# A change to a kernel

A Trainium2 kernel in raw Bass. Each change is traced through the code before it is run; then its result is given, and at the end why.

## The inputs

The reference program's inputs, by name, type and shape:

~~~text
x: float32 [2048, 512]
adj: float32 [2048, 2048]
L0_gnn_adj_scaling_factor: float32 []
L0_gnn_weight: float32 [512, 512]
L0_gnn_wgt_alpha: float32 []
L0_gnn_act_alpha: float32 []
L0_gnn_act_alpha2: float32 []
L0_ffn_gate_w: float32 [512, 8]
L0_ffn_w1: float32 [8, 512, 2048]
L0_ffn_w2: float32 [8, 2048, 512]
~~~

## The kernel

This version passes the check below. Parts that the changes do not touch are left out, as marked.

~~~python
from contextlib import ExitStack
import concourse.bass as bass
from concourse import mybir
P = 128
T, D, E, F, CAP = 2048, 512, 8, 2048, 640
NT = T // P
KD = D // P
NF = F // P
FC = 4
NC = NF // FC
HALF = CAP // 2
SLOT_TILES = [P, P, HALF - 2 * P]
NSEG = len(SLOT_TILES)
MAX_OVER = T // (HALF + 1)
NPT = E + MAX_OVER + 2
COLS = E * 2 * NSEG
WIDTHS = list(range(256, HALF, 8)) + [HALF]
ITEM = NT * P
RING = 4
PIECES = 4
PIECE = ITEM // PIECES
MAGIC = 12582912.0
EPS = 1e-5
ACT_N = 15.0
WGT_N = 7.0
STEP_A = 4
HEAD = RING - 1
HEAD_LAG = 5
CODE_MAX = 4095.0
KEEP_AT = [5, 6, 8]
ALU = mybir.AluOpType
ACT = mybir.ActivationFunctionType
AX = mybir.AxisListType.X
F32 = mybir.dt.float32
F32R = mybir.dt.float32r
BF16 = mybir.dt.bfloat16
I32 = mybir.dt.int32
class Chain:
    def __init__(self, engine, sem):
        self.engine, self.sem, self.n, self.base = engine, sem, 0, 0
    def done(self, ins):
        ins.then_inc(self.sem, 1)
        self.n += 1
    def wait(self):
        self.engine.wait_ge(self.sem, self.base + self.n)
    def then(self, ins):
        self.done(ins)
        self.wait()
def wait_apart(engine, sem, value, tick):
    engine.wait_ge(sem, value)
    engine.sem_inc(tick, 1)
def gnn_moe_kernel(nc, x_in, adj_in, w_in, scal_in, gate_in, experts_in, out, x1_rows):
    with ExitStack() as ctx:
        def sb(name, shape, dt):
            return ctx.enter_context(nc.sbuf_tensor(name, shape, dt))
        def psum(name):
            return ctx.enter_context(nc.psum_tensor(name, [P, 512], F32))
        def sem(name):
            return ctx.enter_context(nc.semaphore(name))
        raw = sb("raw", [P, RING, ITEM], F32)
        hi = sb("hi", [P, RING, ITEM], F32R)
        lo = sb("lo", [P, RING, ITEM], F32R)
        x = sb("x", [P, NT, D], F32)
        S = sb("S", [P, NT, D], F32R)
        fr = sb("fr", [P, 8 * 512], F32R)
        fb = sb("fb", [P, 3 * NSEG * D + KD * HALF + P - SLOT_TILES[-1]], F32)
        wq = fr[:, 0:KD * D].rearrange("p (k n) -> p k n", k=KD)
        qT_hi = fr[:, 2048:3072].rearrange("p (b n) -> p b n", b=2)
        qT_lo = fr[:, 3072:4096].rearrange("p (b n) -> p b n", b=2)
        wraw = fb[:, 0:KD * D].rearrange("p (k n) -> p k n", k=KD)
        q = fb[:, 2048:3072].rearrange("p (b n) -> p b n", b=2)
        sup = fb[:, 3072:4096].rearrange("p (b n) -> p b n", b=2)
        xn1 = fb[:, 4096:4608]
        xn_head = fb[:, 2048:2048 + HEAD * D].rearrange("p (t n) -> p t n", t=HEAD)
        xn1T = fb[:, 4608:5120].rearrange("p (k n) -> p k n", k=KD)
        r_hot = S[:, 0:4, :].rearrange("p a b -> p (a b)").rearrange("p (t r) -> p t r", t=NT)
        payload = S[:, 4:9, :].rearrange("p a b -> p (a b)")[:, 0:NT * 3 * COLS] \
            .rearrange("p (t j c) -> p t j c", t=NT, j=3)
        col_hot = fb[:, 2048:2048 + NT * COLS].rearrange("p (t c) -> p t c", t=NT)
        xT_hi = fr[:, 0:KD * HALF].rearrange("p (k n) -> p k n", k=KD)
        xT_lo = fr[:, KD * HALF:2 * KD * HALF].rearrange("p (k n) -> p k n", k=KD)
        h_hi = fr[:, 8 * HALF:10 * HALF].rearrange("p (b n) -> p b n", b=2)
        h_lo = fr[:, 10 * HALF:12 * HALF].rearrange("p (b n) -> p b n", b=2)
        seg = NSEG * D
        xg = fb[:, 0:seg].rearrange("p (c n) -> p c n", c=NSEG)
        xres = fb[:, seg:2 * seg].rearrange("p (c n) -> p c n", c=NSEG)
        xn2 = fb[:, 2 * seg:3 * seg].rearrange("p (c n) -> p c n", c=NSEG)
        yT_flat = fb[:, 3 * seg:]
        yT = yT_flat[:, 0:KD * HALF].rearrange("p (k n) -> p k n", k=KD)
        ident = sb("ident", [P, P], F32)
        tri = sb("tri", [P, P], BF16)
        ones_b = sb("ones_b", [P, P], BF16)
        mean_w = sb("mean_w", [P, P], F32)
        scal = sb("scal", [P, 5], F32)
# ... lines 95 to 108 left out
        iota_r = sb("iota_r", [P, P], F32)
        rev_i = sb("rev_i", [P, NT], I32)
        tok1 = sb("tok1", [P, NT], F32)
        lgs = sb("lgs", [P, NT, E], F32)
        ex = sb("ex", [P, NT, E], F32)
        key = sb("key", [P, NT, E], F32)
        mask = sb("mask", [P, NT, E], BF16)
        rev_e = sb("rev_e", [P, E], F32)
        small = sb("small", [P, 11, NT], F32)
        cnt = sb("cnt", [P, 6, E], F32)
        over = sb("over", [P, MAX_OVER, E], F32)
        over2 = sb("over2", [P, MAX_OVER, E], F32)
        tab = sb("tab", [P, 4, NPT], F32)
        tab_i = sb("tab_i", [P, 4, NPT], I32)
        empty = sb("empty", [P, COLS], F32)
        slot_idx = sb("slot_idx", [P, COLS], I32)
        slot_p = sb("slot_p", [P, COLS], F32)
        idx_g = sb("idx_g", [P, NSEG], I32)
        idx_s = sb("idx_s", [P, NSEG], I32)
        p_g = sb("p_g", [P, NSEG], F32)
        p_s = sb("p_s", [P, NSEG], F32)
        row_acc = [psum("row_acc0"), psum("row_acc1")]
        y_acc = [psum(f"y_acc{k}") for k in range(KD)]
        tp = [psum("tp0"), psum("tp1")]
        logit_cols = y_acc[0][:, 0:(NT + 1) * E].rearrange("p (t e) -> p t e", t=NT + 1)
        logits = logit_cols[:, 1:NT + 1, :]
        prefix = y_acc[1][:, 0:NT * E]
        tok_ps = y_acc[2][:, 0:COLS]
        prob_ps = row_acc[0][:, 0:2 * COLS]
        counts_ps = y_acc[3][:, 0:E]
        stat_ps = y_acc[3][:, 16:18]
        inv_asf, k_x, k_w, k_sup, k_sq, k_out, eps_c, neg_magic, w_mean, w_scale = (
            con[:, i:i + 1] for i in range(10))
        small_in = sem("small_in")
        w_in_sem = sem("w_in_sem")
        x_in_sem = [sem(f"x_in{g}") for g in range(4)]
        raw_in = [sem(f"raw_in{s}") for s in range(RING)]
        hi_ready = sem("hi_ready")
        lo_ready = sem("lo_ready")
        consts = sem("consts")
        chain_s = sem("vec_chain")
        achain_s = sem("act_chain")
# ... lines 151 to 172 left out
        gate_done = sem("gate_done")
        rows_out = sem("rows_out")
        shift_ready = sem("shift_ready")
        exp_ready = sem("exp_ready")
        mask_ready = sem("mask_ready")
        pos_ready = sem("pos_ready")
        tok_ready = sem("tok_ready")
        prob_ready = sem("prob_ready")
        r_hot_ready = sem("r_hot_ready")
        tok_done = sem("tok_done")
        idx_ready = sem("idx_ready")
        counts_done = sem("counts_done")
        prob_done = sem("prob_done")
# ... lines 186 to 206 left out
        def piece(buf, slot, j):
            return buf[:, slot, j * PIECE:(j + 1) * PIECE]
        def first_items(t):
            k = t - 2
            if 0 <= k < HEAD * PIECES:
                return [(k % HEAD, k // HEAD)]
            return [(HEAD, k - HEAD * PIECES)] if HEAD * PIECES <= k < RING * PIECES else []
        def ring_work(s):
            if s < 3 * FC:
                return [(2 + s // 2, (0, 1) if s % 2 == 0 else (2, 3))]
            return {12: [(8, (0, 1, 2))], 13: [(8, (3,)), (9, (0,))], 14: [(9, (1, 2))], 15: [(9, (3,))]}[s]
        block = ctx.enter_context(nc.Block())
        @block.sync
        def _(sp):
# ... lines 221 to 230 left out
            with sp.Fori(1, NT // RING) as g:
                for s in range(RING):
                    sp.wait_ge(hi_ready, PIECES * (RING * g + s - RING + 1))
                    sp.wait_ge(lo_ready, PIECES * (RING * g + s - RING + 1))
                    sp.dma_start(raw[:, s, :], adj_in[bass.ds(RING * g + s, 1)].rearrange("a p n -> (a p) n")).then_inc(raw_in[s], 16)
            def load_pass(p, e):
                for i in range(2 * NC):
                    first = NT + 8 * p + i - RING + 1
                    sp.wait_ge(hi_ready, PIECES * first)
                    sp.wait_ge(lo_ready, PIECES * first)
                    sp.dma_start(raw[:, i % RING, :], experts_in[bass.ds(e * (2 * NC) + i, 1)].rearrange("a p n -> (a p) n")) \
                        .then_inc(raw_in[i % RING], 16)
            with sp.Fori(0, E) as p:
                load_pass(p, p)
# ... lines 245 to 251 left out
        def _(pool):
# ... lines 253 to 270 left out
            def gather_dma(c, n):
                nc.gpsimd.indirect_dma_start(
                    out=xg[0:n, c, :], out_offset=None, in_=x1_rows[:, :],
                    in_offset=bass.IndirectOffsetOnAxis(ap=idx_g[0:n, c:c + 1], axis=0),
                    bounds_check=T - 1, oob_is_err=False).then_inc(gathered[c], 16)
            with pool.Fori(0, NT) as t:
                pool.wait_ge(x1_ready, t + 1)
                src = x[:, bass.ds(t, 1), :].rearrange("p a n -> p (a n)")
                pool.dma_start(x1_rows[bass.ds(t * P, P), :], src).then_inc(rows_out, 16)
                pool.dma_start(out[bass.ds(t * P, P), :], src).then_inc(rows_out, 16)
            pool.wait_ge(rows_out, 32 * NT)
            pool.wait_ge(idx_ready, 1)
# ... lines 283 to 290 left out
            def gather(p, c):
                n = SLOT_TILES[c]
                col = pool.value_load(tab_i[0:1, 1, bass.ds(p, 1)], min_val=0, max_val=COLS - NSEG)
                nc.gpsimd.tensor_copy(idx_g[:, c:c + 1], slot_idx[:, bass.ds(col + c, 1)]).then_inc(staged, 1)
                nc.gpsimd.tensor_copy(p_g[:, c:c + 1], slot_p[:, bass.ds(col + c, 1)]).then_inc(staged, 1)
                wait_apart(pool, staged, 2 * NSEG * p + 2 * (c + 1), pool_tick)
                gather_dma(c, n)
            def scatter(done, c):
                n = SLOT_TILES[c]
                wait_apart(pool, fin_ready[c], done, pool_tick)
                nc.gpsimd.indirect_dma_start(
                    out=out[:, :], out_offset=bass.IndirectOffsetOnAxis(ap=idx_s[0:n, c:c + 1], axis=0),
                    in_=xres[0:n, c, :], in_offset=None,
                    bounds_check=T - 1, oob_is_err=False).then_inc(scattered[c], 16)
            def rotate(p, c):
                nc.gpsimd.tensor_copy(idx_s[:, c:c + 1], idx_g[:, c:c + 1]).then_inc(rotated, 1)
                nc.gpsimd.tensor_copy(p_s[:, c:c + 1], p_g[:, c:c + 1]).then_inc(rotated, 1)
                wait_apart(pool, rotated, 2 * NSEG * p + 2 * (c + 1), pool_tick)
            def gather_next(p, c):
                with pool.If(p + 1 < n_pass):
                    wait_apart(pool, rows_kept, NSEG * p + c + 1, pool_tick)
                    gather(p + 1, c)
                    pool.nop()
# ... lines 314 to 329 left out
        def _(act):
            ch = Chain(act, achain_s)
            def split_hi(n_ready, slot, j, scale=None):
                if j == 0:
                    act.wait_ge(raw_in[slot], n_ready)
                nc.scalar.activation(piece(hi, slot, j), piece(raw, slot, j), ACT.Copy if scale is None else
                                     ACT.Identity, scale=1.0 if scale is None else scale).then_inc(hi_ready, 1)
            def row_stats(g):
                act.wait_ge(var_ready, g + 1)
                nc.scalar.activation(sd[:], mv[:, :, 1], ACT.Sqrt, bias=eps_c).then_inc(sd_ready, 1)
# ... lines 340 to 344 left out
            for t in range(NT + 2):
# ... lines 346 to 367 left out
                if t % STEP_A == 2 and t + 2 < NT:
                    row_stats((t + 2) // STEP_A)
            def xn1T_copy(step, b):
                act.wait_ge(tp_full, NT + step)
                nc.scalar.activation(xn1T, tp[b][:].rearrange("p (k n) -> p k n", k=KD), ACT.Copy) \
                    .then_inc(xn1T_ready, 1)
            def sd_rows(t):
                act.wait_ge(var_ready, NT // STEP_A + t + 1)
                nc.scalar.activation(sd[:, 0:1], mv[:, 0, 1:2], ACT.Sqrt, bias=eps_c).then_inc(sd_ready, 1)
            def group_b(g, last):
                for j in range(RING):
                    t = RING * g + j
                    slot = (j + 3) % RING
                    turn = g if j < 1 else g + 1
                    if not (last and j == 3):
                        act.wait_ge(acc_full, NT + t)
                        for i in range(PIECES):
                            split_hi(16 * (turn + 1), slot, i, None if last and j >= 1 else inv_asf)
                    xn1T_copy(t, (j - 1) % 2)
                    sd_rows(t)
            def next_item(slot):
                for i in range(PIECES):
                    split_hi(32, slot, i, inv_asf)
            act.wait_ge(acc_full, NT + HEAD)
            next_item(0)
            act.wait_ge(var_ready, NT // STEP_A + HEAD)
            nc.scalar.activation(sd[:, 0:HEAD], mv[:, 0:HEAD, 1], ACT.Sqrt, bias=eps_c).then_inc(sd_ready, HEAD)
            next_item(1)
            for step in range(1, HEAD + 1):
                xn1T_copy(step, (step - 1) % 2)
            sd_rows(HEAD)
            next_item(2)
            with act.Fori(1, 3) as g:
                group_b(g, False)
            group_b(3, True)
            xn1T_copy(NT, 1)
            act.wait_ge(shift_ready, 1)
            nc.scalar.activation(ex[:], lgs[:], ACT.Exp).then_inc(exp_ready, 1)
            def ln_rows(p):
                act.wait_ge(ln_var, p + 1)
                nc.scalar.activation(sd[:, 0:NSEG], mv[:, 0:NSEG, 1], ACT.Sqrt, bias=eps_c).then_inc(ln_sd, 1)
            def xT_copy(p, k):
                act.wait_ge(xt_full, KD * p + k + 1)
                nc.scalar.activation(xT_hi[:, k, :], tp[(k + 1) % 2][:, 0:HALF], ACT.Copy).then_inc(xt_hi, 1)
            def ln_out(p, cs):
                for c in cs:
                    n = SLOT_TILES[c]
                    act.wait_ge(ln_aff, p + 1)
                    nc.scalar.activation(xn2[0:n, c, :], xg[0:n, c, :], ACT.Identity, scale=rs[0:n, c, 0:1],
                                         bias=rs[0:n, c, 3:4]).then_inc(xn2_ready, 1)
# ... lines 418 to 423 left out
            with act.Fori(0, n_pass) as p:
                with act.If(p > 0):
                    act.wait_ge(y_done, NF * p)
                    for k in range(2):
                        nc.scalar.activation(yT[:, k, :], y_acc[k][:, 0:HALF], ACT.Copy).then_inc(yt_act, 1)
                with act.Else():
                    act.nop()
# ... lines 431 to 436 left out
                    def pieces():
                        for item, js in ring_work(s):
                            for j in js:
                                split_hi(16 * (4 + 2 * p + item // RING + 1), item % RING, j)
# ... lines 441 to 467 left out
            for k in range(2):
                nc.scalar.activation(yT[:, k, :], y_acc[k][:, 0:HALF], ACT.Copy).then_inc(yt_act, 1)
        @block.vector
        def _(dve):
            ch = Chain(dve, chain_s)
            v = nc.vector
            def split_lo(done, slot, j, scale=None):
                dve.wait_ge(hi_ready, done + j + 1)
                a, b = piece(raw, slot, j), piece(hi, slot, j).bitcast(F32)
                if scale is None:
                    v.tensor_tensor(piece(lo, slot, j), a, b, ALU.subtract).then_inc(lo_ready, 1)
                else:
                    v.scalar_tensor_tensor(out=piece(lo, slot, j), in0=a, scalar=scale, in1=b, op0=ALU.mult,
                                           op1=ALU.subtract).then_inc(lo_ready, 1)
            def rsqrt(r, var, n, dev):
                root, tmp = r[:, 0:n, 0], r[:, 0:n, 1]
                ch.then(v.reciprocal(root, dev[:, 0:n]))
                ch.then(v.scalar_tensor_tensor(out=tmp, in0=var, scalar=EPS, in1=root, op0=ALU.add, op1=ALU.mult))
                ch.then(v.scalar_tensor_tensor(out=tmp, in0=tmp, scalar=-0.5, in1=root, op0=ALU.mult, op1=ALU.mult))
                ch.then(v.scalar_tensor_tensor(out=root, in0=tmp, scalar=1.5, in1=root, op0=ALU.add, op1=ALU.mult))
# ... lines 488 to 512 left out
            def tile_stats(t):
                g, j = t // STEP_A, t % STEP_A
                if j == 0:
                    dve.wait_ge(x_in_sem[g], 16)
                ch.done(v.bn_stats(bn[:, j, :], x[:, t, :]))
                if j == STEP_A - 1:
                    ch.wait()
                    for i in range(STEP_A):
                        last = v.bn_aggr(mv[:, i, :], bn[:, i, :])
                        if i < STEP_A - 1:
                            ch.done(last)
                    last.then_inc(var_ready, 1)
            def row_scales(g):
                dve.wait_ge(var_ready, g + 1)
                ch.wait()
                dve.wait_ge(sd_ready, g + 2 if g else 1)
                a = aff[:, g % 2]
                rsqrt(a, mv[:, :, 1], STEP_A, sd)
                ch.then(v.tensor_scalar(a[:, :, 2], a[:, :, 0], k_x, None, ALU.mult))
                v.scalar_tensor_tensor(out=a[:, :, 3], in0=mv[:, :, 0], scalar=-1.0, in1=a[:, :, 2],
                                       op0=ALU.mult, op1=ALU.mult).then_inc(aff_ready, 1)
# ... lines 534 to 552 left out
            ch.then(v.tensor_scalar(wraw, wraw, WGT_N, -WGT_N, ALU.min, ALU.max))
            v.tensor_scalar(wq, wraw, MAGIC, MAGIC, ALU.add, ALU.subtract).then_inc(wq_ready, 1)
            for t in range(NT + 3):
                nxt = STEP_A * (t // STEP_A + 1)
# ... lines 557 to 562 left out
                if 1 <= t <= NT:
                    dve.wait_ge(qT_hi_ready, t)
                    with dve.If(need > 0):
                        v.scalar_tensor_tensor(out=qT_lo[:, (t - 1) % 2, :], in0=tp[(t - 1) % 2][:], scalar=-MAGIC,
                                               in1=qT_hi[:, (t - 1) % 2, :].bitcast(F32), op0=ALU.add,
                                               op1=ALU.subtract).then_inc(tp_free, 1)
                    with dve.Else():
                        dve.sem_inc(tp_free, 1)
# ... lines 571 to 581 left out
            def x1_row(t):
                return x[:, bass.ds(t, 1), :].rearrange("p a n -> p (a n)")
            def post(t, acc):
                dve.wait_ge(acc_full, NT + t + 1)
                xt = x1_row(t)
                v.scalar_tensor_tensor(out=xt, in0=acc[:], scalar=k_out, in1=xt, op0=ALU.mult,
                                       op1=ALU.add).then_inc(x1_ready, 1)
                wait_apart(dve, x1_ready, t + 1, vec_tick)
                ch.done(v.bn_stats(bn[:, 0, :], xt))
                wait_apart(dve, chain_s, ch.base + ch.n, vec_tick)
                v.bn_aggr(mv[:, 0, :], bn[:, 0, :]).then_inc(var_ready, 1)
                dve.wait_ge(var_ready, 4 + t + 1)
                dve.wait_ge(sd_ready, 5 + t + 1)
                rsqrt(rs, mv[:, 0:1, 1], 1, sd)
                if t is not HEAD:
                    dve.wait_ge(tp_full, NT + t)
                v.tensor_scalar(xn1, xt, mv[:, 0, 0:1], rs[:, 0, 0:1], ALU.subtract, ALU.mult) \
                    .then_inc(xn1_ready, 1)
            def group_b(g, last):
                for j in range(4):
                    t = 4 * g + j
                    if not (last and j == 3):
                        for i in range(PIECES):
                            split_lo(PIECES * (t + 3), (j + 3) % RING, i, None if last and j >= 1 else inv_asf)
                    post(t, row_acc[j % 2])
            def next_item(item):
                for i in range(PIECES):
                    split_lo(PIECES * item, item % RING, i, inv_asf)
            next_item(RING)
            dve.wait_ge(acc_full, NT + HEAD)
            for t in range(HEAD):
                v.scalar_tensor_tensor(out=x[:, t, :], in0=y_acc[1 + t][:], scalar=k_out, in1=x[:, t, :],
                                       op0=ALU.mult, op1=ALU.add).then_inc(x1_ready, 1)
            for t in range(HEAD):
                dve.wait_ge(x1_ready, t + 1)
                ch.done(v.bn_stats(bn[:, t, :], x[:, t, :]))
            ch.wait()
            for t in range(HEAD):
                v.bn_aggr(mv[:, t, :], bn[:, t, :]).then_inc(var_ready, 1)
            dve.wait_ge(var_ready, 4 + HEAD)
            dve.wait_ge(sd_ready, 5 + HEAD)
            rsqrt(rs, mv[:, 0:HEAD, 1], HEAD, sd)
            for t in range(HEAD):
                v.tensor_scalar(xn_head[:, t, :], x[:, t, :], mv[:, t, 0:1], rs[:, t, 0:1], ALU.subtract,
                                ALU.mult).then_inc(xn1_ready, 1)
            next_item(RING + 1)
            post(HEAD, row_acc[HEAD % 2])
            next_item(RING + 2)
            per_group = 4 * 5
            start = ch.n
            with dve.Fori(1, 3) as g:
                ch.base, ch.n = (g - 1) * per_group, start
                group_b(g, False)
                assert ch.n == start + per_group, (ch.n - start)
            ch.base, ch.n = 0, start + 2 * per_group
            group_b(3, True)
            dve.wait_ge(consts, 1)
            ch.then(v.tensor_scalar(rev_e[:], iota_r[:, 0:E], -1.0, float(E), ALU.mult, ALU.add))
            dve.wait_ge(gate_done, NT)
            def sm(i):
                return small[:, i, :]
            def over_e(a, n=E):
                return a.unsqueeze(2).to_broadcast([P, NT, n])
            mx, km, tot, prob, pos, half, pp, cf, rr, kc, big = (sm(i) for i in range(11))
            ch.then(v.tensor_reduce(mx, logits, AX, ALU.max))
            v.tensor_tensor(lgs[:], logits, over_e(mx), ALU.subtract).then_inc(shift_ready, 1)
            dve.wait_ge(shift_ready, 1)
            ch.then(v.scalar_tensor_tensor(out=key[:], in0=lgs[:], scalar=0.0,
                                           in1=rev_e[:].unsqueeze(1).to_broadcast([P, NT, E]),
                                           op0=ALU.is_equal, op1=ALU.mult))
            ch.then(v.tensor_reduce(km, key[:], AX, ALU.max))
            v.tensor_tensor(mask[:], key[:], over_e(km), ALU.is_equal).then_inc(mask_ready, 1)
            dve.wait_ge(pos_ready, 1)
            dve.wait_ge(mask_ready, 1)
            ch.then(v.tensor_tensor(key[:], prefix.rearrange("p (t e) -> p t e", t=NT), mask[:], ALU.mult))
            ch.then(v.tensor_reduce(pos, key[:], AX, ALU.add))
            ch.done(v.tensor_scalar(big, pos, float(CAP), 1000.0, ALU.is_ge, ALU.mult))
            ch.then(v.tensor_scalar(half, pos, float(HALF), None, ALU.is_ge))
            ch.then(v.scalar_tensor_tensor(out=pp, in0=half, scalar=-float(HALF), in1=pos, op0=ALU.mult, op1=ALU.add))
            ch.then(v.tensor_scalar(cf, pp, -(P - 1) / 2.0, 1.0 / P, ALU.add, ALU.mult))
            ch.then(v.tensor_scalar(cf, cf, MAGIC, MAGIC, ALU.add, ALU.subtract))
            ch.done(v.scalar_tensor_tensor(out=rr, in0=cf, scalar=-float(P), in1=pp, op0=ALU.mult, op1=ALU.add))
            ch.then(v.scalar_tensor_tensor(out=kc, in0=km, scalar=-2.0 * NSEG, in1=cf, op0=ALU.mult, op1=ALU.add))
            ch.then(v.scalar_tensor_tensor(out=kc, in0=half, scalar=float(NSEG), in1=kc, op0=ALU.mult, op1=ALU.add))
            ch.then(v.scalar_tensor_tensor(out=kc, in0=kc, scalar=float(COLS), in1=big, op0=ALU.add, op1=ALU.add))
            ch.then(v.tensor_tensor(col_hot, iota_r[:, 0:COLS].unsqueeze(1).to_broadcast([P, NT, COLS]),
                                    over_e(kc, COLS), ALU.is_equal))
            v.tensor_tensor(payload[:, :, 0, :], col_hot, over_e(tok1[:], COLS), ALU.mult).then_inc(tok_ready, 1)
            for ts in (slice(0, NT // 2), slice(NT // 2, NT)):
                v.tensor_tensor(r_hot[:, ts, :], iota_r[:].unsqueeze(1).to_broadcast([P, NT // 2, P]),
                                rr[:, ts].unsqueeze(2).to_broadcast([P, NT // 2, P]), ALU.is_equal) \
                    .then_inc(r_hot_ready, 1)
            dve.wait_ge(exp_ready, 1)
            ch.then(v.tensor_reduce(tot, ex[:], AX, ALU.add))
            ch.then(v.reciprocal(prob, tot))
            dve.wait_ge(tok_ready, 1)
            ch.then(v.tensor_tensor(payload[:, :, 1, :], col_hot, over_e(prob, COLS), ALU.mult))
            ov, incl, tmp = cnt[:, 1, :], cnt[:, 2, :], cnt[:, 3, :]
            dve.wait_ge(counts_done, 1)
            ch.then(v.tensor_copy(cnt[:, 0, :], counts_ps))
            ch.done(v.tensor_copy(tab[:, 2, 0:E], cnt[:, 0, :]))
            ch.done(v.tensor_copy(tab[:, 0, 0:E], iota_r[:, 0:E]))
            ch.done(v.tensor_scalar(tab[:, 1, 0:E], iota_r[:, 0:E], 2.0 * NSEG, None, ALU.mult))
            ch.done(v.tensor_scalar(ov, cnt[:, 0, :], float(HALF), None, ALU.is_gt))
            ch.then(v.tensor_scalar(incl, cnt[:, 0, :], float(HALF), None, ALU.is_gt))
            dve.wait_ge(tok_done, 1)
            ch.then(v.tensor_scalar(empty[:], tok_ps, 0.0, 2.0 * T, ALU.is_equal, ALU.mult))
            v.scalar_tensor_tensor(out=slot_idx[:], in0=tok_ps, scalar=-1.0, in1=empty[:],
                                   op0=ALU.add, op1=ALU.add).then_inc(idx_ready, 1)
            ch.then(v.tensor_tensor(col_hot, col_hot, over_e(prob, COLS), ALU.mult))
            v.tensor_tensor(payload[:, :, 2, :], col_hot, payload[:, :, 1, :].bitcast(F32), ALU.subtract) \
                .then_inc(prob_ready, 1)
            for sh in (1, 2, 4):
                ch.then(v.tensor_copy(tmp, incl))
                ch.then(v.tensor_tensor(incl[:, sh:E], tmp[:, sh:E], tmp[:, 0:E - sh], ALU.add))
            ch.then(v.tensor_tensor(tmp, incl, ov, ALU.mult))
            ch.then(v.tensor_tensor(over[:], tmp.unsqueeze(1).to_broadcast([P, MAX_OVER, E]),
                                    iota_r[:, 1:1 + MAX_OVER].unsqueeze(2).to_broadcast([P, MAX_OVER, E]),
                                    ALU.is_equal))
            ch.then(v.tensor_tensor(over2[:], over[:], iota_r[:, 0:E].unsqueeze(1).to_broadcast([P, MAX_OVER, E]),
                                    ALU.mult))
            ch.then(v.tensor_reduce(tab[:, 0, E:E + MAX_OVER], over2[:], AX, ALU.add))
            ch.then(v.tensor_tensor(over2[:], over[:], cnt[:, 0, :].unsqueeze(1).to_broadcast([P, MAX_OVER, E]),
                                    ALU.mult))
            ch.then(v.tensor_reduce(tab[:, 2, E:E + MAX_OVER], over2[:], AX, ALU.add))
            ch.done(v.tensor_scalar(tab[:, 2, E:E + MAX_OVER], tab[:, 2, E:E + MAX_OVER], -float(HALF), None,
                                    ALU.add))
            ch.done(v.tensor_scalar(tab[:, 1, E:E + MAX_OVER], tab[:, 0, E:E + MAX_OVER], 2.0 * NSEG, float(NSEG),
                                    ALU.mult, ALU.add))
            ch.then(v.tensor_scalar(tab[:, 3, 0:1], incl[:, E - 1:E], float(E), None, ALU.add))
            ch.then(v.tensor_copy(tab_i[:], tab[:]))
            def ln_stats(p, c):
                n = SLOT_TILES[c]
                wait_apart(dve, gathered[c], 16 * (p + 1), vec_tick)
                ch.done(v.bn_stats(bn[0:n, c, :], xg[0:n, c, :]))
            def ln_var_out():
                wait_apart(dve, chain_s, ch.base + ch.n, vec_tick)
                for c, n in enumerate(SLOT_TILES):
                    ch.done(v.bn_aggr(mv[0:n, c, :], bn[0:n, c, :]))
                ch.wait()
                dve.sem_inc(ln_var, 1)
            def ln_scale(p):
                dve.wait_ge(ln_sd, p + 1)
                rsqrt(rs, mv[:, 0:NSEG, 1], NSEG, sd)
                v.scalar_tensor_tensor(out=rs[:, 0:NSEG, 3], in0=mv[:, 0:NSEG, 0], scalar=-1.0,
                                       in1=rs[:, 0:NSEG, 0], op0=ALU.mult, op1=ALU.mult).then_inc(ln_aff, 1)
            LN_CHAIN = 2 * NSEG + 4
            def xT_copy(p, k):
                dve.wait_ge(xt_hi, KD * p + k + 1)
                v.tensor_tensor(xT_lo[:, k, :], tp[(k + 1) % 2][:, 0:HALF], xT_hi[:, k, :].bitcast(F32),
                                ALU.subtract).then_inc(xt_lo, 1)
            def y_copy(p):
                dve.wait_ge(y_done, NF * p)
                for k in range(2, KD):
                    v.tensor_copy(yT[:, k, :], y_acc[k][:, 0:HALF]).then_inc(yt_vec, 1)
            def final(done, cs):
                for c in cs:
                    n = SLOT_TILES[c]
                    dve.wait_ge(fin_full[c], done)
                    dve.wait_ge(rows_kept, NSEG * done)
                    v.scalar_tensor_tensor(out=xres[0:n, c, :], in0=tp[c % 2][0:n, :], scalar=p_s[0:n, c:c + 1],
                                           in1=xres[0:n, c, :], op0=ALU.mult, op1=ALU.add).then_inc(fin_ready[c], 1)
            for c in range(NSEG):
                ln_stats(0, c)
            ln_var_out()
            dve.wait_ge(prob_done, 1)
            ch.then(v.tensor_copy(slot_p[:], prob_ps[:, 0:COLS]))
            ch.then(v.tensor_tensor(slot_p[:], prob_ps[:, COLS:2 * COLS], slot_p[:], ALU.add))
# ... lines 750 to 759 left out
            with dve.Fori(0, n_pass) as p:
# ... lines 761 to 765 left out
                for s in range(NF):
                    dve.wait_ge(hh_ready, NF * p + s + 1)
                    v.scalar_tensor_tensor(out=h_lo[:, s % 2, :], in0=row_acc[s % 2][:, 0:HALF], scalar=0.0,
                                           in1=h_hi[:, s % 2, :].bitcast(F32), op0=ALU.max,
                                           op1=ALU.subtract).then_inc(hl_ready, 1)
                    def pieces():
                        for item, js in ring_work(s):
                            for j in js:
                                split_lo(PIECES * (NT + 8 * p + item), item % RING, j)
# ... lines 775 to 807 left out
        def _(pe):
            mm = nc.tensor.matmul
            pe.wait_ge(consts, 1)
            for i in range(2):
                pe.wait_ge(w_stat_ready, i + 1)
                src = mv_w[:, i, 0:1]
                mm(stat_ps[:, i:i + 1], mean_w[:], src, start=True, stop=True).then_inc(stat_mm, 1)
            pe.wait_ge(need_ready, 1)
            need = pe.value_load(need_lo[0:1, 0:1], min_val=0, max_val=1)
            def support(u, parts):
                for k in range(KD):
                    for part in parts:
                        last = mm(row_acc[u % 2][:], part[:, u % 2, k * P:(k + 1) * P], wq[:, k, :],
                                  start=(k == 0 and part is qT_hi), stop=(k == KD - 1 and part is parts[-1]))
                last.then_inc(acc_full, 1)
            def head_rows(u):
                pe.wait_ge(S_ready, u + 1)
                pe.wait_ge(lo_ready, HEAD * (u // PIECES + 1))
                for i in range(HEAD):
                    for part in (hi, lo):
                        last = mm(y_acc[1 + i][:], part[:, i, u * P:(u + 1) * P], S[:, u, :],
                                  start=(u == 0 and part is hi), stop=(u == NT - 1 and part is lo))
                    if u == NT - 1:
                        last.then_inc(acc_full, 1)
# ... lines 832 to 849 left out
                        support(u, (qT_hi,))
                if t >= HEAD_LAG:
                    head_rows(t - HEAD_LAG)
            for u in range(NT + 1 - HEAD_LAG, NT):
                head_rows(u)
            def gate_in(step, b, rows=xn1):
                pe.wait_ge(xn1_ready, step)
                for k in range(KD):
                    last = nc.tensor.transpose(tp[b][:, k * P:(k + 1) * P], rows[:, k * P:(k + 1) * P], ident[:])
                last.then_inc(tp_full, 1)
            def gate_out(step):
                pe.wait_ge(xn1T_ready, step)
                dst = logit_cols[:, bass.ds(step, 1), :].rearrange("p a e -> p (a e)")
                for k in range(KD):
                    last = mm(dst, xn1T[:, k, :], gate[:, k, :], start=(k == 0), stop=(k == KD - 1))
                last.then_inc(gate_done, 1)
            def adj_rows(t, j, jts, stop):
                for jt in jts:
                    for part in (hi, lo):
                        last = mm(row_acc[j % 2][:], part[:, j, jt * P:(jt + 1) * P], S[:, jt, :],
                                  start=(jt == 0 and part is hi), stop=(jt == NT - 1 and part is lo))
                if stop:
                    last.then_inc(acc_full, 1)
            def tile(t, j):
                adj_rows(t, j, range(10), False)
                gate_in(t, (j - 1) % 2)
                adj_rows(t, j, range(10, NT), True)
                gate_out(t)
            def tile_and_head_gates(t):
                adj_rows(t, 0, range(4), False)
                for step in range(1, HEAD + 1):
                    gate_in(step, (step - 1) % 2, xn_head[:, step - 1, :])
                    adj_rows(t, 0, range(2 + 2 * step, 4 + 2 * step), False)
                    gate_out(step)
                adj_rows(t, 0, range(10, 14), False)
                gate_in(HEAD + 1, 1)
                adj_rows(t, 0, range(14, NT), True)
                gate_out(HEAD + 1)
            def group_b(g, last):
                for j in range(4):
                    t = 4 * g + j
                    pe.wait_ge(lo_ready, PIECES * (t + 1))
                    if j == 0 and not last:
                        with pe.If(g > 1):
                            tile(t, j)
                        with pe.Else():
                            tile_and_head_gates(t)
                    else:
                        tile(t, j)
            pe.wait_ge(lo_ready, PIECES * RING)
            adj_rows(HEAD, HEAD, range(NT), True)
            with pe.Fori(1, 3) as g:
                group_b(g, False)
            group_b(3, True)
            gate_in(NT, 1)
            gate_out(NT)
            pe.wait_ge(mask_ready, 1)
            mflat = mask[:].rearrange("p t e -> p (t e)")
            mm(prefix, tri[:], mflat, start=True, stop=False)
            for sh in range(1, NT):
                last = mm(prefix[:, sh * E:NT * E], ones_b[:], mflat[:, 0:(NT - sh) * E], start=False,
                          stop=(sh == NT - 1))
            last.then_inc(pos_ready, 1)
            for t in range(NT):
                last = mm(counts_ps, ones_b[:], mask[:, t, :], start=(t == 0), stop=(t == NT - 1))
            last.then_inc(counts_done, 1)
            def by_slot(dst, payloads):
                for t in range(NT):
                    if t % (NT // 2) == 0:
                        pe.wait_ge(r_hot_ready, t // (NT // 2) + 1)
                    last = mm(dst, r_hot[:, t, :], payload[:, t, payloads, :].rearrange("p j c -> p (j c)"),
                              start=(t == 0), stop=(t == NT - 1))
                return last
            pe.wait_ge(tok_ready, 1)
            by_slot(tok_ps, slice(0, 1)).then_inc(tok_done, 1)
            pe.wait_ge(prob_ready, 1)
            by_slot(prob_ps, slice(1, 3)).then_inc(prob_done, 1)
            def xT(p, k):
                pe.wait_ge(xn2_ready, NSEG * (p + 1))
                if k >= 2:
                    pe.wait_ge(xt_lo, KD * p + k - 1)
                at = 0
                for c, n in enumerate(SLOT_TILES):
                    last = nc.tensor.transpose(tp[(k + 1) % 2][:, at:at + n], xn2[0:n, c, k * P:(k + 1) * P],
                                               ident[0:n, 0:n])
                    at += n
                last.then_inc(xt_full, 1)
            def final(done, c):
                if c == 0:
                    pe.wait_ge(yt_act, 2 * done)
                    pe.wait_ge(yt_vec, 2 * done)
                if c >= 2:
                    pe.wait_ge(fin_ready[c - 2], done)
                for k in range(KD):
                    at = k * HALF + c * P
                    last = nc.tensor.transpose(tp[c % 2][:, k * P:(k + 1) * P], yT_flat[:, at:at + P], ident[:])
                last.then_inc(fin_full[c], 1)
# ... lines 947 to 960 left out
            def down(p, s, w):
                item = 2 * (s // FC) + 1
                if s % FC == 0:
                    pe.wait_ge(lo_ready, PIECES * (NT + 8 * p + item + 1))
                pe.wait_ge(hl_ready, NF * p + s + 1)
                for k in range(KD):
                    at = (s % FC) * D + k * P
                    for i, (a, b) in enumerate(((hi, h_hi), (hi, h_lo), (lo, h_hi))):
                        last = mm(y_acc[k][:, 0:w], a[:, item % RING, at:at + P], b[:, s % 2, 0:w],
                                  start=(s == 0 and i == 0), stop=(s == NF - 1 and i == 2))
                last.then_inc(y_done, 1)
# ... lines 972 to 1005 left out
                def narrowest(i):
                    if i == len(WIDTHS) - 1:
                        expert_pass(p, WIDTHS[i])
                        return
                    with pe.If(n_tok <= WIDTHS[i]):
                        expert_pass(p, WIDTHS[i])
                    with pe.Else():
                        narrowest(i + 1)
                    pe.nop()
# ... lines 1015 to 1017 left out
def kernel(**inputs):
# ... lines 1019 to 1033 left out
        ], axis=2).reshape(E * NC * 2, P, ITEM),
# ... lines 1035 to 1037 left out
    ins = [nc.dram_tensor(k, a.shape, mb.dt.from_np(a.dtype), kind="ExternalInput").ap()
           for k, a in arrays.items()]
    out = nc.dram_tensor("out_rows", (T, D), mb.dt.float32, kind="ExternalOutput").ap()
    x1_rows = nc.dram_tensor("x1_rows", (T, D), mb.dt.float32, kind="Internal").ap()
# ... lines 1042 to 1045 left out
~~~

## The check

Each version is built for the chip and then run in the instruction-level simulator with its race detector on. The run must end, and the outputs must be finite and agree with the reference within bounds. A version can fail by a data race, a semaphore race, a deadlock, NaN or inf, wrong values, a read of memory that it has not written, or a refusal by the build. The simulator fills memory that was never written with NaN and refuses most reads of bytes that still belong to an earlier tile.

## Change 1, to the kernel above

~~~diff
--- before.py
+++ after.py
@@ -25,6 +25,7 @@
 WGT_N = 7.0
 STEP_A = 4
 HEAD = RING - 1
+EARLY = NT - RING
 HEAD_LAG = 5
 CODE_MAX = 4095.0
 KEEP_AT = [5, 6, 8]
@@ -73,9 +74,10 @@
         xn1 = fb[:, 4096:4608]
         xn_head = fb[:, 2048:2048 + HEAD * D].rearrange("p (t n) -> p t n", t=HEAD)
         xn1T = fb[:, 4608:5120].rearrange("p (k n) -> p k n", k=KD)
-        r_hot = S[:, 0:4, :].rearrange("p a b -> p (a b)").rearrange("p (t r) -> p t r", t=NT)
-        payload = S[:, 4:9, :].rearrange("p a b -> p (a b)")[:, 0:NT * 3 * COLS] \
-            .rearrange("p (t j c) -> p t j c", t=NT, j=3)
+        r_hot = fr[:, 0:NT * P].rearrange("p (t r) -> p t r", t=NT)
+        tok_by_col = fr[:, NT * P:NT * (P + COLS)].rearrange("p (t c) -> p t c", t=NT)
+        prob_by_col = S[:, 0:3, :].rearrange("p a b -> p (a b)")[:, 0:NT * 2 * COLS] \
+            .rearrange("p (t j c) -> p t j c", t=NT, j=2)
         col_hot = fb[:, 2048:2048 + NT * COLS].rearrange("p (t c) -> p t c", t=NT)
         xT_hi = fr[:, 0:KD * HALF].rearrange("p (k n) -> p k n", k=KD)
         xT_lo = fr[:, KD * HALF:2 * KD * HALF].rearrange("p (k n) -> p k n", k=KD)
@@ -401,7 +403,7 @@
                 group_b(g, False)
             group_b(3, True)
             xn1T_copy(NT, 1)
-            act.wait_ge(shift_ready, 1)
+            act.wait_ge(shift_ready, 2)
             nc.scalar.activation(ex[:], lgs[:], ACT.Exp).then_inc(exp_ready, 1)
             def ln_rows(p):
                 act.wait_ge(ln_var, p + 1)
@@ -604,9 +606,57 @@
                         for i in range(PIECES):
                             split_lo(PIECES * (t + 3), (j + 3) % RING, i, None if last and j >= 1 else inv_asf)
                     post(t, row_acc[j % 2])
+                    if last and j == 1:
+                        choose(slice(0, EARLY), 1)
+                    if last and j == 2:
+                        assign_slots(slice(0, EARLY), 1)
             def next_item(item):
                 for i in range(PIECES):
                     split_lo(PIECES * item, item % RING, i, inv_asf)
+            dve.wait_ge(consts, 1)
+            ch.then(v.tensor_scalar(rev_e[:], iota_r[:, 0:E], -1.0, float(E), ALU.mult, ALU.add))
+            mx, km, tot, prob, pos, half, pp, cf, rr, kc, big = (small[:, i, :] for i in range(11))
+            def spread(a, ts, n):
+                return a[:, ts].unsqueeze(2).to_broadcast([P, ts.stop - ts.start, n])
+            def along(a, ts, n):
+                return a[:, 0:n].unsqueeze(1).to_broadcast([P, ts.stop - ts.start, n])
+            def choose(ts, part):
+                dve.wait_ge(gate_done, ts.stop)
+                ch.then(v.tensor_reduce(mx[:, ts], logits[:, ts, :], AX, ALU.max))
+                v.tensor_tensor(lgs[:, ts, :], logits[:, ts, :], spread(mx, ts, E), ALU.subtract) \
+                    .then_inc(shift_ready, 1)
+                dve.wait_ge(shift_ready, part)
+                ch.then(v.scalar_tensor_tensor(out=key[:, ts, :], in0=lgs[:, ts, :], scalar=0.0,
+                                               in1=along(rev_e, ts, E), op0=ALU.is_equal, op1=ALU.mult))
+                ch.then(v.tensor_reduce(km[:, ts], key[:, ts, :], AX, ALU.max))
+                v.tensor_tensor(mask[:, ts, :], key[:, ts, :], spread(km, ts, E), ALU.is_equal).then_inc(mask_ready, 1)
+            def assign_slots(ts, part):
+                dve.wait_ge(pos_ready, part)
+                dve.wait_ge(mask_ready, part)
+                p_, h_, pp_, cf_, kc_ = pos[:, ts], half[:, ts], pp[:, ts], cf[:, ts], kc[:, ts]
+                before = prefix.rearrange("p (t e) -> p t e", t=NT)
+                ch.then(v.tensor_tensor(key[:, ts, :], before[:, ts, :], mask[:, ts, :], ALU.mult))
+                ch.then(v.tensor_reduce(p_, key[:, ts, :], AX, ALU.add))
+                ch.done(v.tensor_scalar(big[:, ts], p_, float(CAP), 1000.0, ALU.is_ge, ALU.mult))
+                ch.then(v.tensor_scalar(h_, p_, float(HALF), None, ALU.is_ge))
+                ch.then(v.scalar_tensor_tensor(out=pp_, in0=h_, scalar=-float(HALF), in1=p_, op0=ALU.mult,
+                                               op1=ALU.add))
+                ch.then(v.tensor_scalar(cf_, pp_, -(P - 1) / 2.0, 1.0 / P, ALU.add, ALU.mult))
+                ch.then(v.tensor_scalar(cf_, cf_, MAGIC, MAGIC, ALU.add, ALU.subtract))
+                ch.done(v.scalar_tensor_tensor(out=rr[:, ts], in0=cf_, scalar=-float(P), in1=pp_, op0=ALU.mult,
+                                               op1=ALU.add))
+                ch.then(v.scalar_tensor_tensor(out=kc_, in0=km[:, ts], scalar=-2.0 * NSEG, in1=cf_, op0=ALU.mult,
+                                               op1=ALU.add))
+                ch.then(v.scalar_tensor_tensor(out=kc_, in0=h_, scalar=float(NSEG), in1=kc_, op0=ALU.mult,
+                                               op1=ALU.add))
+                ch.then(v.scalar_tensor_tensor(out=kc_, in0=kc_, scalar=float(COLS), in1=big[:, ts], op0=ALU.add,
+                                               op1=ALU.add))
+                ch.then(v.tensor_tensor(col_hot[:, ts, :], along(iota_r, ts, COLS), spread(kc, ts, COLS),
+                                        ALU.is_equal))
+                v.tensor_tensor(tok_by_col[:, ts, :], col_hot[:, ts, :], spread(tok1, ts, COLS), ALU.mult) \
+                    .then_inc(tok_ready, 1)
+                v.tensor_tensor(r_hot[:, ts, :], along(iota_r, ts, P), spread(rr, ts, P), ALU.is_equal) \
+                    .then_inc(r_hot_ready, 1)
             next_item(RING)
             dve.wait_ge(acc_full, NT + HEAD)
             for t in range(HEAD):
@@ -635,47 +685,12 @@
                 assert ch.n == start + per_group, (ch.n - start)
             ch.base, ch.n = 0, start + 2 * per_group
             group_b(3, True)
-            dve.wait_ge(consts, 1)
-            ch.then(v.tensor_scalar(rev_e[:], iota_r[:, 0:E], -1.0, float(E), ALU.mult, ALU.add))
-            dve.wait_ge(gate_done, NT)
-            def sm(i):
-                return small[:, i, :]
-            def over_e(a, n=E):
-                return a.unsqueeze(2).to_broadcast([P, NT, n])
-            mx, km, tot, prob, pos, half, pp, cf, rr, kc, big = (sm(i) for i in range(11))
-            ch.then(v.tensor_reduce(mx, logits, AX, ALU.max))
-            v.tensor_tensor(lgs[:], logits, over_e(mx), ALU.subtract).then_inc(shift_ready, 1)
-            dve.wait_ge(shift_ready, 1)
-            ch.then(v.scalar_tensor_tensor(out=key[:], in0=lgs[:], scalar=0.0,
-                                           in1=rev_e[:].unsqueeze(1).to_broadcast([P, NT, E]),
-                                           op0=ALU.is_equal, op1=ALU.mult))
-            ch.then(v.tensor_reduce(km, key[:], AX, ALU.max))
-            v.tensor_tensor(mask[:], key[:], over_e(km), ALU.is_equal).then_inc(mask_ready, 1)
-            dve.wait_ge(pos_ready, 1)
-            dve.wait_ge(mask_ready, 1)
-            ch.then(v.tensor_tensor(key[:], prefix.rearrange("p (t e) -> p t e", t=NT), mask[:], ALU.mult))
-            ch.then(v.tensor_reduce(pos, key[:], AX, ALU.add))
-            ch.done(v.tensor_scalar(big, pos, float(CAP), 1000.0, ALU.is_ge, ALU.mult))
-            ch.then(v.tensor_scalar(half, pos, float(HALF), None, ALU.is_ge))
-            ch.then(v.scalar_tensor_tensor(out=pp, in0=half, scalar=-float(HALF), in1=pos, op0=ALU.mult, op1=ALU.add))
-            ch.then(v.tensor_scalar(cf, pp, -(P - 1) / 2.0, 1.0 / P, ALU.add, ALU.mult))
-            ch.then(v.tensor_scalar(cf, cf, MAGIC, MAGIC, ALU.add, ALU.subtract))
-            ch.done(v.scalar_tensor_tensor(out=rr, in0=cf, scalar=-float(P), in1=pp, op0=ALU.mult, op1=ALU.add))
-            ch.then(v.scalar_tensor_tensor(out=kc, in0=km, scalar=-2.0 * NSEG, in1=cf, op0=ALU.mult, op1=ALU.add))
-            ch.then(v.scalar_tensor_tensor(out=kc, in0=half, scalar=float(NSEG), in1=kc, op0=ALU.mult, op1=ALU.add))
-            ch.then(v.scalar_tensor_tensor(out=kc, in0=kc, scalar=float(COLS), in1=big, op0=ALU.add, op1=ALU.add))
-            ch.then(v.tensor_tensor(col_hot, iota_r[:, 0:COLS].unsqueeze(1).to_broadcast([P, NT, COLS]),
-                                    over_e(kc, COLS), ALU.is_equal))
-            v.tensor_tensor(payload[:, :, 0, :], col_hot, over_e(tok1[:], COLS), ALU.mult).then_inc(tok_ready, 1)
-            for ts in (slice(0, NT // 2), slice(NT // 2, NT)):
-                v.tensor_tensor(r_hot[:, ts, :], iota_r[:].unsqueeze(1).to_broadcast([P, NT // 2, P]),
-                                rr[:, ts].unsqueeze(2).to_broadcast([P, NT // 2, P]), ALU.is_equal) \
-                    .then_inc(r_hot_ready, 1)
+            choose(slice(EARLY, NT), 2)
+            assign_slots(slice(EARLY, NT), 2)
             dve.wait_ge(exp_ready, 1)
             ch.then(v.tensor_reduce(tot, ex[:], AX, ALU.add))
             ch.then(v.reciprocal(prob, tot))
-            dve.wait_ge(tok_ready, 1)
-            ch.then(v.tensor_tensor(payload[:, :, 1, :], col_hot, over_e(prob, COLS), ALU.mult))
+            ch.then(v.tensor_tensor(prob_by_col[:, :, 0, :], col_hot, spread(prob, slice(0, NT), COLS), ALU.mult))
             ov, incl, tmp = cnt[:, 1, :], cnt[:, 2, :], cnt[:, 3, :]
             dve.wait_ge(counts_done, 1)
             ch.then(v.tensor_copy(cnt[:, 0, :], counts_ps))
@@ -688,8 +703,8 @@
             ch.then(v.tensor_scalar(empty[:], tok_ps, 0.0, 2.0 * T, ALU.is_equal, ALU.mult))
             v.scalar_tensor_tensor(out=slot_idx[:], in0=tok_ps, scalar=-1.0, in1=empty[:],
                                    op0=ALU.add, op1=ALU.add).then_inc(idx_ready, 1)
-            ch.then(v.tensor_tensor(col_hot, col_hot, over_e(prob, COLS), ALU.mult))
-            v.tensor_tensor(payload[:, :, 2, :], col_hot, payload[:, :, 1, :].bitcast(F32), ALU.subtract) \
+            ch.then(v.tensor_tensor(col_hot, col_hot, spread(prob, slice(0, NT), COLS), ALU.mult))
+            v.tensor_tensor(prob_by_col[:, :, 1, :], col_hot, prob_by_col[:, :, 0, :].bitcast(F32), ALU.subtract) \
                 .then_inc(prob_ready, 1)
             for sh in (1, 2, 4):
                 ch.then(v.tensor_copy(tmp, incl))
@@ -896,6 +911,27 @@
                             tile_and_head_gates(t)
                     else:
                         tile(t, j)
+                    if last and j == 2:
+                        choices(slice(0, EARLY), 1)
+                    if last and j == 3:
+                        tokens(slice(0, EARLY), 1)
+            mflat = mask[:].rearrange("p t e -> p (t e)")
+            def choices(ts, part):
+                pe.wait_ge(mask_ready, part)
+                mm(prefix[:, ts.start * E:ts.stop * E], tri[:], mflat[:, ts.start * E:ts.stop * E], start=True,
+                   stop=False)
+                for sh in range(1, ts.stop):
+                    a = max(ts.start, sh)
+                    last = mm(prefix[:, a * E:ts.stop * E], ones_b[:], mflat[:, (a - sh) * E:(ts.stop - sh) * E],
+                              start=False, stop=(sh == ts.stop - 1))
+                last.then_inc(pos_ready, 1)
+            def tokens(ts, part):
+                pe.wait_ge(tok_ready, part)
+                pe.wait_ge(r_hot_ready, part)
+                for t in range(ts.start, ts.stop):
+                    last = mm(tok_ps, r_hot[:, t, :], tok_by_col[:, t, :], start=(t == 0), stop=(t == NT - 1))
+                if ts.stop == NT:
+                    last.then_inc(tok_done, 1)
             pe.wait_ge(lo_ready, PIECES * RING)
             adj_rows(HEAD, HEAD, range(NT), True)
             with pe.Fori(1, 3) as g:
@@ -903,27 +939,16 @@
             group_b(3, True)
             gate_in(NT, 1)
             gate_out(NT)
-            pe.wait_ge(mask_ready, 1)
-            mflat = mask[:].rearrange("p t e -> p (t e)")
-            mm(prefix, tri[:], mflat, start=True, stop=False)
-            for sh in range(1, NT):
-                last = mm(prefix[:, sh * E:NT * E], ones_b[:], mflat[:, 0:(NT - sh) * E], start=False,
-                          stop=(sh == NT - 1))
-            last.then_inc(pos_ready, 1)
+            choices(slice(EARLY, NT), 2)
             for t in range(NT):
                 last = mm(counts_ps, ones_b[:], mask[:, t, :], start=(t == 0), stop=(t == NT - 1))
             last.then_inc(counts_done, 1)
-            def by_slot(dst, payloads):
-                for t in range(NT):
-                    if t % (NT // 2) == 0:
-                        pe.wait_ge(r_hot_ready, t // (NT // 2) + 1)
-                    last = mm(dst, r_hot[:, t, :], payload[:, t, payloads, :].rearrange("p j c -> p (j c)"),
-                              start=(t == 0), stop=(t == NT - 1))
-                return last
-            pe.wait_ge(tok_ready, 1)
-            by_slot(tok_ps, slice(0, 1)).then_inc(tok_done, 1)
+            tokens(slice(EARLY, NT), 2)
             pe.wait_ge(prob_ready, 1)
-            by_slot(prob_ps, slice(1, 3)).then_inc(prob_done, 1)
+            for t in range(NT):
+                last = mm(prob_ps, r_hot[:, t, :], prob_by_col[:, t, :, :].rearrange("p j c -> p (j c)"),
+                          start=(t == 0), stop=(t == NT - 1))
+            last.then_inc(prob_done, 1)
             def xT(p, k):
                 pe.wait_ge(xn2_ready, NSEG * (p + 1))
                 if k >= 2:
~~~

### Trace

1. Hunks in order.
 - `EARLY = NT - RING` = 12.
 - `r_hot` moves from S to `fr[:, 0:2048]`. `tok_by_col` takes `fr[:, 2048:2816]`, and `prob_by_col` takes `S[:, 0:3]`.
 - ACT's wait before Exp becomes `shift_ready` 2.
 - Vector `group_b` calls `choose` after j==1 and `assign_slots` after j==2 of the last group. Both are defined later in the block, and `rev_e` is made before the pass over the tiles.
 - The old routing block becomes second calls for tiles 12 to 15. The probability payload is now written to `prob_by_col`.
 - Tensor `group_b` calls `choices` after tile 14 and `tokens` after tile 15. Second calls stand at the end.
 - Semaphores: `shift_ready`, `mask_ready`, `pos_ready`, `tok_ready` and `r_hot_ready` each go to 2.
 - PSUM: logits in `y_acc[0]`, prefix in `y_acc[1]`, `tok_ps` in `y_acc[2]`, counts in `y_acc[3]`.

2. Sizes. COLS = 8·2·3 = 48. `tok_by_col` is 16·48 = 768 elements, ending at 2816 of 4096. `prob_by_col` is 16·2·48 = 1536 = 3·512 exactly. No new allocation is made, and every shape fits.

3. Names. `choose`, `assign_slots`, `choices`, `tokens`, `mflat` and `mx`..`big` are bound after `group_b` is defined but before `group_b(3, True)` runs. In the `Fori` trips `last` is False, so nothing is called there. `along(rev_e, ts, E)` slices the handle with `a[:, 0:n]`, which is legal.

4. Does the chain count break? `rev_e` adds one `ch.then` before `start = ch.n` is taken, so `start` includes it. The per-group assertion covers only g=1,2, which add no new instructions. In the last group `ch.base` is 0 and `ch.n` is a true total, so the extra counts in `choose` stay consistent with later `wait_apart(dve, chain_s, ch.base + ch.n, ...)`.

5. Are the logits for tiles 0 to 11 written when `choose(slice(0, 12), 1)` reads them? `gate_out(step)` writes `logit_cols` column `step`, and `logits` starts at column 1, so steps 1..12 give logits 0..11. Steps 1 to 4 run in `tile_and_head_gates(4)`, and then `tile(t)` runs step t. `dve.wait_ge(gate_done, ts.stop)` waits for 12, the completion of step 12 in tile 12. The bytes themselves are covered.

6. Is anything cyclic? `choose` follows `post(13)` and needs gate 12, which precedes tile 13 on TensorE. After tile 14, PE waits `mask_ready` 1, which needs only `choose`. `post(14)` needs `acc_full` from tile 14, which PE has given. `assign_slots` needs `pos_ready` 1 from `choices`. Tile 15's `gate_in(15)` needs `post(14)`, already ahead of `assign_slots`. `tokens` needs `tok_ready` 1 and `r_hot_ready` 1, both raised before `post(15)`. No cycle appears.

7. Accumulation bits. `choices(slice(12, 16), 2)` opens with `start=True` in the bank of `y_acc[1]`, whose columns 0:96 are finished. The Trainium skill's PSUM page says `first_mm` clears bits and not data, so the early prefix survives, and nothing accumulates there again. In part 2, sh=1..12 start at column 96, sh=13 at 104, sh=15 at 120. The mask source begins at `(a - sh) * E`, e.g. tile 11 at sh=1 and tile 0 at sh=12, which is the right sum. `tok_ps` starts at t=0 and continues at t=12. Between them only banks `y_acc[0]`, `y_acc[1]`, `y_acc[3]` and the row and transpose banks are written. Its bits hold.

8. Prefix bank: could PE's part 2 write `y_acc[1]` while VectorE reads it in part 1? The read into `key` is closed by `ch.then`, and part 2 waits `mask_ready` 2, raised later by the same engine. That order is real.

9. The logits bank needs the same test. `choose` part 1 has two readers of `y_acc[0]`: `tensor_reduce(mx[:, ts], logits[:, ts, :], ...)` and `tensor_tensor(lgs[:, ts, :], logits[:, ts, :], ...)`. Meanwhile TensorE still has `gate_out(13)`, `gate_out(14)`, `gate_out(15)` and `gate_out(16)` to run, each writing `y_acc[0]` on all 128 partitions. Which lines separate them?
 - `gate_out(13)`: in `tile(13, 1)`, `adj_rows(..., True)` raises `acc_full` before `gate_out(13)`. `post(13)` waits for that `acc_full` (NT+14), and for `tp_full` NT+13, raised by `gate_in(13)`, also earlier. Neither is after `gate_out(13)`, and `gate_done` 12 excludes it.
 - `gate_out(14)`: `gate_in(14)` waits `xn1_ready` 14, raised at the end of `post(13)`, immediately before `choose`. PE then runs jt 10..15, waits `xn1T_ready` 14 and writes. ACT's `xn1T_copy(14)` waits only `tp_full`. Tile 14's `lo_ready` threshold 60 was met by splits done at t=11. Nothing makes `gate_out(14)` wait for `choose`; the first PE wait on it, `mask_ready` 1 in `choices`, comes after tile 14.

10. Does a difference in columns excuse this? Columns 8..103 are read while 104..119 are written, so no byte is shared. They lie in one 2 KiB bank and the same quadrants, however. The Trainium skill's PSUM page says a TensorE write and a VectorE read on one bank and quadrant at once raise `PSUM_COLLISION`, disjoint columns included, and that guarding must be by bank and quadrant. In the version before, `dve.wait_ge(gate_done, NT)` kept all reads after every gate write. With 12 in its place, the pair is unordered.

11. `gate_out(15)` is in tile 15, after `choices` has waited `mask_ready` 1, which follows both reads of part 1. So only steps 13 and 14 are exposed. Part 2 waits `gate_done` 16 and is safe.

12. SBUF reuse. `fr` holds `wq` and `qT`, last read by `support` before the tile pass; `xn1` chains through PE and places `r_hot` writes well after. `xT_hi` overwrites `r_hot` only after `xt_full`, which TensorE raises after the `prob_ps` matmuls, completed in program order. `prob_by_col` over S follows `gate_done` 16, hence all `adj_rows`. `col_hot` over `xn_head` follows gates 1..3. `col_hot` is rescaled after `tok_done`, which follows `tok_ready` 2. `ex` waits both parts of `lgs`. These all close.

13. Weighing: buffers, counts, sums and deadlock paths hold. What remains is the early read of the logits bank, with `gate_out(13)` and `gate_out(14)` unordered against it. A race detector that treats a PSUM bank as one resource should report it first. The remaining doubt is whether the check goes by bank and by actual overlap in time. The forecast is a data race of the PSUM bank kind.

Verdict before the run: it fails with a data race (chance of passing: 24 in 100).

### Result

The version failed with a data race.

~~~text
PsumBankConflict: PSUM bank conflict (core 0): DVE READ(y_acc0) and the earlier PE WRITE(y_acc0) both use PSUM bank 2, partitions 0-31, and nothing orders them: the earlier instruction is PE instruction #682 and engine DVE is only synchronized with PE instructions through #678.
Prior Instruction I-3612 :  PE Matmult out=[dt.float32@y_acc0_set+104:[[512, 128], [1, 8]]] in=[dt.float32@gate_set+24:[[32, 128], [1, 8]], dt.float32@fb_set+4992:[[5952, 128], [1, 128]]] start_tensor_calc=False stop_tensor_calc=True tile_size=(128, 128) tile_position=(0, 0)  update:S[gate_done]++1
Current Instruction I-2041 : DVE TensorReduce wait:S[gate_done]>=12 out=[dt.float32@small_set:[[176, 128], [1, 12]]] in=[dt.float32@y_acc0_set+8:[[512, 128], [8, 12], [1, 8]]] op=AluOpType.max axis=AxisListType.X  update:S[vec_chain]++1
~~~

## Trying a fix

Step 9 found it: PE instruction #682 is the last matmul of `gate_out(13)` (`y_acc0` offset 104, column 13), and the DVE `TensorReduce` waiting `gate_done` 12 is `choose` part 1. A repair must order the bank's step 13 before both reads and step 14 after them.

~~~diff
--- before.py
+++ after.py
@@ -622,5 +622,5 @@
                 return a[:, 0:n].unsqueeze(1).to_broadcast([P, ts.stop - ts.start, n])
             def choose(ts, part):
-                dve.wait_ge(gate_done, ts.stop)
+                dve.wait_ge(gate_done, min(ts.stop + 1, NT))
                 ch.then(v.tensor_reduce(mx[:, ts], logits[:, ts, :], AX, ALU.max))
                 v.tensor_tensor(lgs[:, ts, :], logits[:, ts, :], spread(mx, ts, E), ALU.subtract) \
@@ -886,8 +886,10 @@
                 if stop:
                     last.then_inc(acc_full, 1)
-            def tile(t, j):
+            def tile(t, j, after_choose=False):
                 adj_rows(t, j, range(10), False)
                 gate_in(t, (j - 1) % 2)
                 adj_rows(t, j, range(10, NT), True)
+                if after_choose:
+                    pe.wait_ge(shift_ready, 1)
                 gate_out(t)
             def tile_and_head_gates(t):
@@ -911,5 +913,5 @@
                             tile_and_head_gates(t)
                     else:
-                        tile(t, j)
+                        tile(t, j, last and j == 2)
                     if last and j == 2:
                         choices(slice(0, EARLY), 1)
~~~

`gate_done` 13 puts step 13 before both reads, and `shift_ready` 1, raised by the second read after the first has completed, puts step 14 after them. No cycle arises: `gate_out(13)` needs nothing of `choose`, and `choose` needs nothing of tile 14. Part 2 still waits for 16, and `shift_ready` rises to 2 only after step 16. The main risk is a second conflict in a left-out part that the first one hid. Chance of passing: 88 in 100.

The patched version passed the check.

The run confirms that the check passes with both waits; neither wait was run alone, and the patched version was not run on a chip. The patch cures the fault: it orders the write the run named and the next one, `gate_out(14)`. It gives up overlap: part 1 of `choose` now also waits for step 13, and `gate_out(14)` for part 1's two logit reads. The printed code shows no other place to mend. The word "must" in the try is too strict: by the printed lines, letting part 1 wait for `gate_done` 14 would also order both writes, each before the reads; that was not run.

## Why change 1 failed

The rule that decides is the PSUM page's: accesses of two engines to one bank and quadrant must be ordered, even where their columns differ. Before the change, `dve.wait_ge(gate_done, NT)` gave that order to both logit reads, because TensorE had no gate write left by then.

A run on a chip would be harmed when the two overlap: the PSUM page reports status 1004 and mostly wrong data for the colliding reader. The failing version was not run on one.

The trace in hindsight. The forecast before the run was right. Steps 9 and 10 decided it and hold: the first shows what `post(13)` waits for, the second gives the bank rule for disjoint columns. The result settles the doubt in step 13: the checker goes by bank and by missing order. The pair with `gate_out(14)` was not reported; by the printed lines it was open too. Step 9 names signals raised in printed lines; step 12 rests in part on left-out lines, such as those that call `xT`. Step 7 wrongly lists the row banks among those written between the two parts of `tokens`: part 1 runs after the last `adj_rows`, and `prob_ps` is written after part 2. Its conclusion on `tok_ps` does not depend on this.

To carry over. When a change reads part of a PSUM tile early while TensorE still writes other columns, check that every remaining access of another engine to that bank and quadrant is ordered against the read, not just the writes to the columns read.
